# A change to a kernel

A Trainium2 kernel in Tile. Each change is traced through the code before it is run; then its result is given, and at the end why.

## The kernel

This version passes the check below. Parts that the changes do not touch are left out, as marked.

~~~python
import math
from contextlib import ExitStack
import concourse.bass as bass
import concourse.tile as tile
from concourse import mybir
from concourse._compat import with_exitstack
from concourse.masks import make_identity
F32 = mybir.dt.float32
BF16 = mybir.dt.bfloat16
I32 = mybir.dt.int32
AF = mybir.ActivationFunctionType
ALU = mybir.AluOpType
AX = mybir.AxisListType
PSUM = bass.MemoryType.PSUM
DRAM = bass.MemoryType.DRAM
P = 128
GN = 4
GE = 4
AHEAD = 3
TI = 18
TO = 17
UE = 9
EPS = 1e-5
SLOPE = 0.2
TOP_K = 2
CAPACITY_FACTOR = 1.25
@with_exitstack
def gnn_ffn_kernel(ctx: ExitStack, tc: tile.TileContext, x, src, dst, W, att_src, att_dst, bias,
                   g_gamma, g_beta, Wr, br, W1, b1, W2, b2, f_gamma, f_beta, out):
    nc = tc.nc
    N, D = x.shape
    E = src.shape[0]
    H, C = att_src.shape
    HC = H * C
    NX, _, F = W1.shape
    KD = D // P
    KF = F // P
    KH = HC // P
    C1 = C + 1
    MW = H * C1
    TW = MW + H
    NT = -(-N // P)
    NA = (NT + 1) * P
    groups = [list(range(t, min(t + GN, NT))) for t in range(0, NT, GN)]
    def rows(t):
        return min(P, N - t * P)
    ctx.enter_context(tc.manual_schedule())
    keep = ctx.enter_context(tc.tile_pool(name="keep", bufs=1))
    dram = ctx.enter_context(tc.tile_pool(name="dram", bufs=1, space=DRAM))
    table = dram.tile([N, TW], F32, name="table")
    target = dram.tile([N, 2 * H], F32, name="target")
    x1 = dram.tile([N, D], F32, name="x1")
    x1b = dram.tile([N, D], F32, name="x1b")
    acc = [dram.tile([NA, MW], F32, name=f"acc{i}") for i in range(2)]
    both = [dram.tile([D, N], F32, name=f"both{i}") for i in range(2)]
    def node_rows(t2d, ts, w):
        full = [t for t in ts if rows(t) == P]
        got = []
        if full:
            a = t2d[full[0] * P:(full[-1] + 1) * P, 0:w]
            got.append((P, 0, len(full), a.rearrange("(c p) d -> p c d", p=P)))
        if len(full) < len(ts):
            t = ts[-1]
            a = t2d[t * P:t * P + rows(t), 0:w]
            got.append((rows(t), len(full), len(ts), a.rearrange("(c p) d -> p c d", c=1)))
        return got
    def spans(ts):
        full = [t for t in ts if rows(t) == P]
        got = [(P, 0, len(full))] if full else []
        if len(full) < len(ts):
            got.append((rows(ts[-1]), len(full), len(ts)))
        return got
    def across(v, n):
        return bass.AP(tensor=v.tensor, offset=v.offset, ap=[[0, P], [1, n]])
    first = ExitStack()
    once = first.enter_context(tc.tile_pool(name="once", bufs=1))
    early = ExitStack()
    pa1 = early.enter_context(tc.tile_pool(name="pa1", bufs=1))
    W_sb = pa1.tile([P, KD, HC], F32, name="W_sb")
    nc.scalar.dma_start(W_sb, W.rearrange("(k p) f -> p k f", p=P))
    att_c = pa1.tile([P, 2, KH], F32, name="att_c")
    for s, att in enumerate((att_src, att_dst)):
        with nc.allow_non_contiguous_dma(reason="one value of each row"):
            nc.scalar.dma_start(att_c[:, s, :], bass.AP(tensor=att.tensor, offset=att.offset,
                                                        ap=[[1, P], [P, KH]]))
    def load_rows(pool, name, of, ts, bufs):
        got = pool.tile([P, GN, D], F32, name=name, bufs=bufs)
        for r, c0, c1, a in node_rows(of, ts, D):
            nc.sync.dma_start(got[:r, c0:c1, :], a)
        return got
    pa = early.enter_context(tc.tile_pool(name="pa", bufs=3))
    xg = {i: load_rows(pa, "xa", x, ts, 5) for i, ts in enumerate(groups[:4])}
    CE = -(-E // P)
    CE += -CE % 16
    NC_ = -(-E // CE)
    last_n = E - (NC_ - 1) * CE
    FAR = 2 * N + 2 * P
    drow_i = pa1.tile([P, CE], I32, name="drow_i")
    nc.gpsimd.memset(drow_i, FAR)
    srow_i = pa1.tile([P, CE], I32, name="srow_i")
# ... lines 101 to 110 left out
    ends_i = pa1.tile([P, 4], I32, name="ends_i")
# ... lines 112 to 121 left out
    for name, v in (("bias", bias), ("gg", g_gamma), ("gb", g_beta), ("fg", f_gamma), ("fb", f_beta)):
        vec[name] = keep.tile([P, D], F32, name=f"v_{name}")
        nc.sync.dma_start(vec[name], across(v, D))
    Wr_sb = keep.tile([P, KD, NX], F32, name="Wr_sb")
    nc.sync.dma_start(Wr_sb, Wr.rearrange("(k p) e -> p k e", p=P))
    br_sb = keep.tile([1, NX], F32, name="br_sb")
    nc.sync.dma_start(br_sb, br.rearrange("(o e) -> o e", o=1))
    b1_sb = keep.tile([NX, F], F32, name="b1_sb")
    nc.sync.dma_start(b1_sb, b1)
    b2_sb = keep.tile([NX, D], F32, name="b2_sb")
    nc.sync.dma_start(b2_sb, b2)
    ident = keep.tile([P, P], F32, name="ident")
    make_identity(nc, ident)
    i_pj = once.tile([P, P], I32, name="i_pj")
    nc.gpsimd.iota(i_pj, pattern=[[1, P]], base=0, channel_multiplier=-1)
    i_p = keep.tile([P, 1], I32, name="i_p")
    nc.gpsimd.iota(i_p, pattern=[[1, 1]], base=0, channel_multiplier=1)
    pcol = keep.tile([P, 1], F32, name="pcol")
    nc.vector.tensor_copy(pcol, i_p)
    eps = keep.tile([P, 1], F32, name="eps")
    nc.vector.memset(eps, EPS)
    ones_c = keep.tile([P, 1], F32, name="ones_c")
    nc.vector.memset(ones_c, 1.0)
    ones_r = keep.tile([1, P], F32, name="ones_r")
    nc.vector.memset(ones_r, 1.0)
    guess = keep.tile([1, TOP_K, NX], F32, name="guess")
    nc.vector.memset(guess, 0.0)
    earlier = keep.tile([1, NX, NX], F32, name="earlier")
    number = keep.tile([1, NX], F32, name="number")
    w1s = keep.tile([P, TOP_K, KD, F], F32, name="w1s")
    w2s = keep.tile([P, TOP_K, KF, D], F32, name="w2s")
    b1c = keep.tile([P, KF, TOP_K], F32, name="b1c")
    b2c = keep.tile([P, KD, TOP_K], F32, name="b2c")
    chosen = keep.tile([1, TOP_K + 1, NX], F32, name="chosen")
    def moments(pool, mv, ts, get):
        bn = pool.tile([P, GN, 6], F32, name="bn")
        for j, t in enumerate(ts):
            r = rows(t)
            nc.vector.bn_stats(bn[:r, j, :], get(j, r))
            nc.vector.bn_aggr(mv[:r, j, :], bn[:r, j, :])
    def inverse_std(pool, rstd, mv, ts):
        std = pool.tile([P, GN], F32, name="std")
        for r, c0, c1 in spans(ts):
            nc.scalar.activation(std[:r, c0:c1], mv[:r, c0:c1, 1], AF.Sqrt, bias=eps[:r])
            nc.vector.reciprocal(rstd[:r, c0:c1], std[:r, c0:c1])
    def norm_stats(pool, mv, rstd, ts, get):
        moments(pool, mv, ts, get)
        inverse_std(pool, rstd, mv, ts)
    ad_all = pa1.tile([P, NT, 2 * H], F32, name="ad_all")
    nc.gpsimd.memset(ad_all[:, NT - 1, :], 0.0)
    tg_all = once.tile([P, NT, 2 * H], F32, name="tg_all")
    t3_all = once.tile([P, NT, 6 * H + 1], BF16, name="t3_all")
    prow = once.tile([P, 1], F32, name="prow")
    nc.vector.tensor_scalar(prow, pcol, 1.0, None, op0=ALU.add)
    nc.gpsimd.tensor_copy(t3_all[:, :, 6 * H], prow.to_broadcast([P, NT]))
    psa = early.enter_context(tc.tile_pool(name="psa", bufs=2, space=PSUM))
    attbd = pa1.tile([P, KH, 2 * H], F32, name="attbd")
# ... lines 179 to 182 left out
    part = pa1.tile([P, P], F32, name="part")
    nc.vector.memset(part, 1.0 / D)
    p_m = psa.tile([P, 2, D], F32, name="pT")
# ... lines 186 to 189 left out
    WT = pa1.tile([P, KH, D], F32, name="WT")
    for k in range(KH):
        pw = psa.tile([P, 2, D], F32, name="pT")
# ... lines 193 to 195 left out
    WE = pa1.tile([P, KD, HC + 2 * H], F32, name="WE")
    nc.vector.tensor_copy(WE[:, :, :HC], W_sb)
    for d in range(KD):
        pw = psa.tile([P, 2, D], F32, name="pT")
# ... lines 200 to 202 left out
        nc.vector.tensor_copy(WE[:, d, HC:], pw[:, 0, :2 * H])
    pairs = [list(range(t, min(t + 2, NT))) for t in range(0, NT, 2)]
    PG = GN // 2
    tbs, xTs, stats = {}, {}, {}
    def row_stats(q):
        if q >= len(pairs):
            return
        g, ts = q // PG, groups[q // PG]
        if q % PG == 0:
            if g not in xg:
                xg[g] = load_rows(pa, "xa", x, ts, 5)
            stats[g] = (pa.tile([P, GN, 2], F32, name="mv", bufs=4),
                        pa.tile([P, GN], F32, name="rstd", bufs=4))
        mv = stats[g][0]
        bn = pa.tile([P, 2, 6], F32, name="bn")
        for i, t in enumerate(pairs[q]):
            r, j = rows(t), t % GN
            nc.vector.bn_stats(bn[:r, i, :], xg[g][:r, j, :])
            nc.vector.bn_aggr(mv[:r, j, :], bn[:r, i, :])
    def deviations(q):
        if 0 <= q < len(pairs) and pairs[q][-1] == groups[q // PG][-1]:
            mv, rstd = stats[q // PG]
            inverse_std(pa, rstd, mv, groups[q // PG])
    def transposed(q):
        if q >= len(pairs):
            return
        g = q // PG
        pT = psa.tile([P, 2, D], F32, name="pT")
        for i, t in enumerate(pairs[q]):
            r, j = rows(t), t % GN
            for d in range(KD):
                nc.tensor.transpose(pT[:, i, d * P:d * P + r], xg[g][:r, j, d * P:(d + 1) * P],
                                    ident[:r, :r])
        xTs[q] = pa.tile([P, 2, KD, P], F32, name="xT")
        pv = pT.rearrange("p i (d q) -> p i d q", d=KD)
        for r, c0, c1 in spans(pairs[q]):
            nc.scalar.copy(xTs[q][:, c0:c1, :, :r], pv[:, c0:c1, :, :r])
        if pairs[q][-1] == groups[g][-1]:
            del xg[g]
            if g + 5 < len(groups):
                xg[g + 5] = load_rows(pa, "xa", x, groups[g + 5], 5)
    def products(q):
        g, ts = q // PG, groups[q // PG]
        if q % PG == 0:
            tbs[g] = pa.tile([P, GN, TW], F32, name="tb")
        tb = tbs[g]
        ph = psa.tile([P, 2, 512], F32, name="ph")
        xT = xTs.pop(q)
        for i, t in enumerate(pairs[q]):
            r = rows(t)
            for d in range(KD):
                nc.tensor.matmul(ph[:r, i, :HC + 2 * H], xT[:, i, d, :r], WE[:, d, :],
                                 start=(d == 0), stop=(d == KD - 1))
        t0 = pairs[q][0]
        j0 = t0 % GN
        rstd = stats[g][1]
        for i, t in enumerate(pairs[q]):
            r, j = rows(t), t % GN
            nc.scalar.mul(tb[:r, j, :MW].rearrange("p (h c) -> p h c", h=H)[:, :, :C],
                          ph[:r, i, :HC].rearrange("p (h c) -> p h c", h=H), rstd[:r, j:j + 1])
            nc.scalar.mul(ad_all[:r, t, :], ph[:r, i, HC:HC + 2 * H], rstd[:r, j:j + 1])
        if pairs[q][-1] == ts[-1]:
            for r, c0, c1 in spans(ts):
                nc.gpsimd.memset(
                    tb[:r, c0:c1, :MW].rearrange("p t (h c) -> p t h c", h=H)[:, :, :, C], 1.0)
                nc.gpsimd.tensor_copy(tb[:r, c0:c1, MW:],
                                      ad_all[:r, ts[0] + c0:ts[0] + c1, :H])
            for r, c0, c1, a in node_rows(table, ts, TW):
                nc.sync.dma_start(a, tb[:r, c0:c1, :])
            del tbs[g], stats[g]
    def target_values(t0, t1):
        n = t1 - t0
        tg = tg_all[:, t0:t1, :]
        z = pa.tile([P, n, H], F32, name="z", bufs=1)
# ... lines 277 to 280 left out
        for i in range(3):
            part = t3_all[:, t0:t1, 2 * H * i:2 * H * (i + 1)]
            nc.vector.tensor_copy(part, left)
            if i < 2:
                rest = pa.tile([P, n, 2 * H], F32, name=f"rest{i}", bufs=1)
                nc.vector.tensor_sub(rest, left, part)
                left = rest
    def tables(others):
        steps = len(pairs)
        transposed(0)
        for q in range(4):
            row_stats(q)
            deviations(q - 1)
        done = 0
        for q in range(steps):
            deviations(q + 3)
            transposed(q + 1)
            products(q)
            row_stats(q + 4)
            next(others, None)
            at = pairs[q][0]
            if at - done >= NT // 3 and steps - q > 4:
                target_values(done, at)
                done = at
        for _ in others:
            pass
        target_values(done, NT)
    stat = keep.tile([P, NT, 3], F32, name="stat")
    mean = keep.tile([1, D], F32, name="mean")
    sm0 = keep.tile([1, D + 1], F32, name="sm0")
    def node_tiles(pool, ts, *sources):
        a = [pool.tile([P, GN, MW], F32, name=f"a{i}") for i in range(len(sources))]
        for a_s, a_d in zip(a, sources):
            for r, c0, c1, a_r in node_rows(a_d, ts, MW):
                nc.sync.dma_start(a_s[:r, c0:c1, :], a_r)
        xc = pool.tile([P, GN, D + 1], F32, name="xc")
        for r, c0, c1, a_r in node_rows(x, ts, D):
            nc.sync.dma_start(xc[:r, c0:c1, :D], a_r)
        return *a, xc
    def nodes(pool, pm, a0, xc, ts, parts=((0, NT),), pool1=None):
        t0 = ts[0]
        den = pool.tile([P, GN, H], F32, name="den")
# ... lines 323 to 327 left out
        o = (pool1 or pool).tile([P, GN, D], F32, name="o")
        ob = (pool1 or pool).tile([P, GN, D], F32, name="ob")
# ... lines 330 to 338 left out
        mv = pool.tile([P, GN, 2], F32, name="mvc")
        moments(pool, mv, ts, lambda j, r: ob[:r, j, :])
        yield
        rstd = pool.tile([P, GN], F32, name="rstdc")
        off = pool.tile([P, GN], F32, name="offc")
        inverse_std(pool, rstd, mv, ts)
        for r, c0, c1 in spans(ts):
            nc.vector.scalar_tensor_tensor(off[:r, c0:c1], mv[:r, c0:c1, 0], -1.0,
                                           rstd[:r, c0:c1], op0=ALU.mult, op1=ALU.mult)
        for j, t in enumerate(ts):
            r = rows(t)
            nc.scalar.activation(o[:r, j, :], ob[:r, j, :], AF.Identity, bias=off[:r, j:j + 1],
                                 scale=rstd[:r, j:j + 1])
        yield
        for r, c0, c1 in spans(ts):
# ... lines 354 to 359 left out
        mv2 = pool.tile([P, GN, 2], F32, name="mv2")
# ... lines 361 to 366 left out
        rstd2 = pool.tile([P, GN], F32, name="rstd2")
        inverse_std(pool, rstd2, mv2, ts)
        for r, c0, c1 in spans(ts):
# ... lines 370 to 372 left out
            nc.vector.scalar_tensor_tensor(stat[:r, t0 + c0:t0 + c1, 2], mv2[:r, c0:c1, 0], -1.0,
                                           rstd2[:r, c0:c1], op0=ALU.mult, op1=ALU.mult)
        for j, t in enumerate(ts):
            r = rows(t)
            nc.tensor.matmul(pm[-1], stat[:r, t, 1:2], xc[:r, j, :],
# ... lines 378 to 381 left out
        if t0 < parts[-1][0]:
            yield
            with_beta((pool1 or pool).tile([P, GN, D], F32, name="xb"), xc, ts)
    def with_beta(xb, xc, ts):
        for r, c0, c1 in spans(ts):
            nc.vector.tensor_add(xb[:r, c0:c1, :], xc[:r, c0:c1, :D],
                                 vec["fb"][:r, None, :].to_broadcast([r, c1 - c0, D]))
        for r, c0, c1, a in node_rows(x1b, ts, D):
            nc.sync.dma_start(a, xb[:r, c0:c1, :])
    def row_mean(to, sm, n):
        nc.vector.tensor_scalar(to, sm[:, :D], sm[:, D:], 1.0 / n, op0=ALU.subtract, op1=ALU.mult)
    def logits(p, pool, m, name):
# ... lines 394 to 397 left out
        mean_c = pool.tile([P, KD], F32, name=f"mean_c{name}")
# ... lines 399 to 405 left out
        lg = pool.tile([1, NX], F32, name=f"lg{name}")
        nc.vector.tensor_add(lg, p_lg, br_sb)
        return lg
    def best(pool, v, oh, name):
        vj = v[:, None, :].to_broadcast([1, NX, NX])
        ve = v[:, :, None].to_broadcast([1, NX, NX])
        gt, same, tied, ahead = (pool.tile([1, NX, NX], F32, name=f"{n}{name}")
# ... lines 413 to 418 left out
        rank = pool.tile([1, NX], F32, name=f"rank{name}")
# ... lines 420 to 422 left out
    CT = TI * P
    tiles_of = [TO] * (NT - 1) + [TI]
    src_c = once.tile([P, TI, NT], I32, name="src_c")
    wrow_d = dram.tile([NT, CT], BF16, name="wrow_d")
    jrow = once.tile([P, P], F32, name="jrow")
    in_order = once.tile([1, 1], I32, name="in_order")
    BITS = (N - 1).bit_length()
    assert BITS + 7 <= 24
    pq = early.enter_context(tc.tile_pool(name="pq", bufs=1))
    psq = early.enter_context(tc.tile_pool(name="psq", bufs=1, space=PSUM))
    def stretches():
        i_ej = pq.tile([1, NX, NX], I32, name="i_ej")
        nc.gpsimd.iota(i_ej, pattern=[[-1, NX], [1, NX]], base=0, channel_multiplier=0)
        i_e = pq.tile([1, NX], I32, name="i_e")
        nc.gpsimd.iota(i_e, pattern=[[1, NX]], base=0, channel_multiplier=0)
        p_few = psq.tile([P, 8], F32, name="p_few")
# ... lines 439 to 441 left out
        yield
        first_of = pq.tile([P, NT], I32, name="first_of")
        nc.gpsimd.iota(first_of, pattern=[[P, NT]], base=0, channel_multiplier=0)
        first_f = pq.tile([P, NT], F32, name="first_f")
        nc.vector.tensor_copy(first_f, first_of)
        tcol = pq.tile([P, 1], F32, name="tcol")
        nc.vector.tensor_scalar(tcol, pcol, float(P), None, op0=ALU.mult)
        yield
        ends = pq.tile([P, 4], F32, name="ends")
        nc.vector.tensor_copy(ends, ends_i)
        under = pq.tile([P, NT], F32, name="under")
        nc.vector.tensor_scalar(under, first_f, ends[:, 0:1], None, op0=ALU.is_lt)
        bound = pq.tile([P, 1], F32, name="bound")
        nc.vector.tensor_reduce(bound, under, AX.X, ALU.add)
        nc.vector.tensor_scalar(bound, bound, float(P), None, op0=ALU.mult)
        yield
        less = pq.tile([P, CE], F32, name="less")
        nc.vector.tensor_scalar(less, drow_i, bound, None, op0=ALU.is_lt)
        yield
        n_less = pq.tile([P, 1], F32, name="n_less")
        nc.vector.tensor_reduce(n_less, less, AX.X, ALU.add)
        yield
        here = pq.tile([P, NT], F32, name="here")
        nc.vector.tensor_scalar(here, first_f, bound, n_less, op0=ALU.is_equal, op1=ALU.mult)
        past = pq.tile([P, NT], F32, name="past")
        nc.vector.tensor_scalar(past, first_f, ends[:, 3:4], None, op0=ALU.is_gt)
        nc.vector.scalar_tensor_tensor(here, past, float(CE), here, op0=ALU.mult, op1=ALU.max)
        yield
# ... lines 470 to 473 left out
        start_i = pq.tile([P, 1], I32, name="start_i")
        nc.vector.tensor_scalar(start_i[:NT], p_first[:NT], float(E - CT), None, op0=ALU.min)
        drow2 = pq.tile([P, CT], I32, name="drow2")
        srow2 = pq.tile([P, CT], I32, name="srow2")
# ... lines 478 to 482 left out
        column = pq.tile([P, CT], I32, name="column")
        nc.gpsimd.iota(column, pattern=[[1, CT]], base=0, channel_multiplier=0)
        by_tile = pq.tile([P, 6], F32, name="by_tile")
        first_c, edges_c, nodes_c, rest_c, half_c, mid_c = (by_tile[:NT, i:i + 1] for i in range(6))
        after = pq.tile([P, 1], F32, name="after")
# ... lines 488 to 493 left out
        nc.vector.tensor_scalar(nodes_c, tcol[:NT], -1.0, float(N), op0=ALU.mult, op1=ALU.add)
        nc.vector.tensor_scalar(nodes_c, nodes_c, float(P), None, op0=ALU.min)
        nc.vector.tensor_sub(rest_c, edges_c, nodes_c)
        nc.vector.tensor_scalar(half_c, rest_c, -0.5, 0.5, op0=ALU.mult, op1=ALU.add)
# ... lines 498 to 500 left out
        bad = pq.tile([P, 4], F32, name="bad")
        reach = pq.tile([P, 1], F32, name="reach")
# ... lines 503 to 510 left out
        loop = pq.tile([P, CE], F32, name="loop")
# ... lines 512 to 521 left out
        place = pq.tile([P, CT], F32, name="place")
# ... lines 523 to 525 left out
        above = pq.tile([P, CT], I32, name="above")
        nc.vector.tensor_scalar(above[:NT], place[:NT], float(P - 1), float(1 << BITS),
                                op0=ALU.min, op1=ALU.mult)
        yield
        packed = pq.tile([P, CT], I32, name="packed")
        nc.vector.tensor_tensor(packed[:NT], above[:NT], srow2[:NT], ALU.add)
        yield
        for b in range(7):
# ... lines 534 to 536 left out
            nc.vector.copy_predicated(packed[:NT, :CT - step], above[:NT, step:],
                                      packed[:NT, step:])
            yield
        srow = pq.tile([P, CT], F32, name="srow")
        nc.gpsimd.tensor_copy(srow[:NT], packed[:NT])
        nc.scalar.activation(place[:NT], column[:NT], AF.Square, bias=mid_c)
        none = pq.tile([P, CT], I32, name="none")
# ... lines 544 to 548 left out
        wrow_b = pq.tile([P, CT], BF16, name="wrow_b")
# ... lines 550 to 552 left out
        for k0 in range(0, TI, 4):
            n = min(4, TI - k0)
            p_t = psq.tile([P, 4, P], F32, name="p_t")
            for k in range(n):
# ... lines 557 to 562 left out
        badt = pq.tile([P, 2], F32, name="badt")
        room = pq.tile([P, 1], F32, name="room")
# ... lines 565 to 574 left out
        counts = pq.tile([1, 6], F32, name="counts")
        nc.vector.tensor_copy(counts, p_bad)
        nc.vector.tensor_scalar(counts[:, 3:4], counts[:, 3:4], float(N), None, op0=ALU.not_equal)
        n_bad = pq.tile([1, 1], F32, name="n_bad")
# ... lines 579 to 582 left out
    ewc = keep.tile([P, 3 * TOP_K], F32, name="ewc")
    hit = keep.tile([1, 1], I32, name="hit")
    def route(pool, p0):
        def row(name, *shape):
            return pool.tile([1, *shape], F32, name=f"r_{name}", bufs=1)
        lg = yield from logits(p0, pool, mean, "")
        def softmax(v, name):
            mx, sh, ex, sm, rc, res = (row(f"{name}{i}", n)
                                       for i, n in enumerate((1, NX, NX, 1, 1, NX)))
            nc.vector.tensor_reduce(mx, v, AX.X, ALU.max)
            nc.vector.tensor_scalar(sh, v, mx, None, op0=ALU.subtract)
            yield
            nc.scalar.activation(ex, sh, AF.Exp)
            yield
            nc.vector.tensor_reduce(sm, ex, AX.X, ALU.add)
            nc.vector.reciprocal(rc, sm)
            nc.vector.tensor_scalar(res, ex, rc, None, op0=ALU.mult)
            return res
# ... lines 601 to 606 left out
        sc = row("sc", NX)
        nc.vector.tensor_scalar(sc, il, capacity, 1.0, op0=ALU.mult, op1=ALU.min)
        rs = row("rs", NX)
        nc.vector.tensor_mul(rs, rw, sc)
# ... lines 611 to 647 left out
    def by_tiles():
        AH = 2
        V = 6 * H + 1
        units = [(t, k0, min(UE, tiles_of[t] - k0)) for t in range(NT)
                 for k0 in range(0, tiles_of[t], UE)]
        with tc.tile_pool(name="pe", bufs=1) as pe, \
                tc.tile_pool(name="pcw", bufs=2) as pcw, tc.tile_pool(name="pco", bufs=1) as pco, \
                tc.tile_pool(name="psh", bufs=3, space=PSUM) as psh, \
                ExitStack() as st:
            of_edges = ExitStack()
            psc = of_edges.enter_context(tc.tile_pool(name="psc", bufs=1, space=PSUM))
            pw = of_edges.enter_context(tc.tile_pool(name="pw", bufs=2))
            pwg = of_edges.enter_context(tc.tile_pool(name="pwg", bufs=AH + 2))
            psa2 = of_edges.enter_context(tc.tile_pool(name="psa2", bufs=2, space=PSUM))
            psw = of_edges.enter_context(tc.tile_pool(name="psw", bufs=2, space=PSUM))
            pm = [psc.tile([1, D + 1], F32, name="pm")]
            LATE = groups[-2][0]
            parts = ((0, GN), (GN, LATE), (LATE, NT))
            got, wb, ohT, oh, ad, ms, po, group = {}, {}, {}, {}, {}, {}, {}, {}
            def gather(u):
                t, k0, n = u
                got[u] = pwg.tile([P, UE, TW], F32, name="rows_w")
                for k in range(n):
                    nc.gpsimd.indirect_dma_start(
                        out=got[u][:, k, :], out_offset=None, in_=table,
                        in_offset=bass.IndirectOffsetOnAxis(ap=src_c[:, k0 + k, t:t + 1], axis=0))
            def is_last(u):
                return u[1] + u[2] == tiles_of[u[0]]
            def tile_rows(t):
                if t < NT:
                    wb[t] = pw.tile([P, CT], BF16, name="wb")
                    c = tiles_of[t] * P
                    nc.sync.dma_start(wb[t][:, :c], wrow_d[t:t + 1, :c].to_broadcast([P, c]))
            def across_rows(u):
                t, k0, n = u
                ohT[u] = pw.tile([P, UE * P], BF16, name="ohT", bufs=3)
                nc.vector.tensor_scalar(ohT[u][:, :n * P], wb[t][:, k0 * P:(k0 + n) * P], pcol,
                                        None, op0=ALU.is_equal)
                if is_last(u):
                    del wb[t]
                    tile_rows(t + 2)
            def targets(u):
                t, k0, n = u
                ad[u] = psa2.tile([P, UE * (V + H)], F32, name="ad")
                for k in range(n):
                    nc.tensor.matmul(ad[u][:, k * V:(k + 1) * V], ohT[u][:, k * P:(k + 1) * P],
                                     t3_all[:, t, :], start=True, stop=True)
                del ohT[u]
            def values(u):
                return ad[u][:, :u[2] * V].rearrange("p (k v) -> p k v", v=V)
            def edge_weights(u):
                return ad[u][:, UE * V:UE * V + u[2] * H].rearrange("p (k h) -> p k h", h=H)
            def weights(u):
                n = u[2]
                rs, av = got[u][:, :n], values(u)
                adv = pw.tile([P, UE, 2 * H], F32, name="adv")[:, :n]
                nc.vector.tensor_reduce(
                    adv, av[:, :, :6 * H].rearrange("p k (s v) -> p k v s", s=3), AX.X, ALU.add)
                z, z2, z3 = (pw.tile([P, UE, H], F32, name=name)[:, :n]
                             for name in ("zw", "z2w", "z3w"))
                nc.vector.tensor_add(z, rs[:, :, MW:], adv[:, :, :H])
                nc.vector.scalar_tensor_tensor(z2, z, SLOPE, z, op0=ALU.mult, op1=ALU.max)
                nc.vector.tensor_sub(z3, z2, adv[:, :, H:])
                nc.scalar.activation(edge_weights(u), z3, AF.Exp)
            def edge_rows(u):
                n = u[2]
                oh[u] = pw.tile([P, UE, P], F32, name="oh")
                nc.vector.tensor_tensor(oh[u][:, :n], jrow[:, None, :].to_broadcast([P, n, P]),
                                        values(u)[:, :, 6 * H:].to_broadcast([P, n, P]),
                                        ALU.is_equal)
            def messages(u):
                n = u[2]
                ms[u] = pw.tile([P, UE, MW], F32, name="ms")
                nc.vector.tensor_tensor(
                    ms[u][:, :n].rearrange("p t (h c) -> p t h c", h=H),
                    got.pop(u)[:, :n, :MW].rearrange("p t (h c) -> p t h c", h=H),
                    edge_weights(u)[:, :, :, None].to_broadcast([P, n, H, C1]), ALU.mult)
                del ad[u]
            def sums(u):
                t, k0, n = u
                if k0 == 0:
                    po[t] = psw.tile([P, MW], F32, name="po_w")
                m, e = ms.pop(u), oh.pop(u)
                for k in range(n):
                    nc.tensor.matmul(po[t], e[:, k, :], m[:, k, :], start=(k0 + k == 0),
                                     stop=(k0 + k == tiles_of[t] - 1))
            def node_sums(t):
                j, r = t % GN, rows(t)
                a0 = group[t // GN][0]
                nc.vector.scalar_tensor_tensor(a0[:r, j, :], a0[:r, j, :], 2.0, po.pop(t)[:r],
                                               op0=ALU.mult, op1=ALU.add)
            def likely():
                nc.vector.tensor_copy(sm0, pm[-1])
                mean0 = pe.tile([1, D], F32, name="mean0")
                row_mean(mean0, sm0, GN * P)
                p = psh.tile([P, GN * P], F32, name="ph_e")
# ... lines 744 to 747 left out
                prod = pe.tile([1, TOP_K, NX], F32, name="prod_l")
                for k in range(TOP_K):
                    nc.vector.tensor_mul(prod[:, k, :], guess[:, k, :], number)
                which = pe.tile([1, TOP_K], F32, name="which")
                nc.vector.tensor_reduce(which, prod, AX.X, ALU.add)
                which_i = pe.tile([1, TOP_K], I32, name="which_i")
# ... lines 754 to 765 left out
            def experts(g):
                ts = groups[g]
                xe = load_rows(pe, "xe", x1, ts, 1)
                yield
                for j, t in enumerate(ts):
                    r = rows(t)
                    nc.scalar.activation(xe[:r, j, :], xe[:r, j, :], AF.Identity,
# ... lines 773 to 776 left out
                for d in range(KD):
                    pT.append(psh.tile([P, GN * P], F32, name="ph_e"))
                    for j, t in enumerate(ts):
                        r = rows(t)
                        nc.tensor.transpose(pT[d][:, j * P:j * P + r],
                                            xe[:r, j, d * P:(d + 1) * P], ident[:r, :r])
                yield
                xT = pe.tile([P, KD, GN * P], F32, name="xT_e", bufs=2)
                for d in range(KD):
                    nc.scalar.copy(xT[:, d, :n], pT[d][:, :n])
                hT = pe.tile([P, TOP_K * KF, GN * P], F32, name="hT_e")
                ph = {}
                def hidden(m):
                    k, c = divmod(m, KF)
                    ph[m] = psh.tile([P, GN * P], F32, name="ph_e")
                    for d in range(KD):
                        nc.tensor.matmul(ph[m][:, :n], w1s[:, k, d, c * P:(c + 1) * P],
                                         xT[:, d, :n], start=(d == 0), stop=(d == KD - 1))
                def gelu(m):
                    k, c = divmod(m, KF)
                    nc.scalar.activation(hT[:, m, :n], ph.pop(m)[:, :n], AF.Gelu,
                                         bias=b1c[:, c, k:k + 1])
# ... lines 799 to 804 left out
                for k in range(TOP_K):
                    y = pe.tile([P, KD, GN * P], F32, name=f"y{k}_e")
                    for d in range(KD):
                        py = psh.tile([P, GN * P], F32, name="ph_e")
# ... lines 809 to 816 left out
            def further(chains):
                return [c for c in chains if next(c, chains) is None]
            U = len(units)
# ... lines 820 to 827 left out
            EG = 7
            begun, free_at = 0, 0
            def forward(n):
# ... lines 831 to 837 left out
                if (sought is not None and sought not in running and free_at <= n <= U - 12
                        and begun < len(groups) and begun not in waiting
                        and begun not in with_nodes):
                    running.append(experts(begun))
                    begun, free_at = begun + 1, n + EG
            late = []
            waiting = set(range(len(groups)))
            for n in range(U + 2):
                if n + AH < U:
# ... lines 847 to 875 left out
            sm = pe.tile([1, D + 1], F32, name="sm")
            nc.vector.tensor_add(sm, sm0, pm[-1])
            of_edges.close()
            pf = st.enter_context(tc.tile_pool(name="pf", bufs=1))
            take = slots(pf)
            psm = st.enter_context(tc.tile_pool(name="psm", bufs=5, space=PSUM))
            ahead = [final_loads(take, i) for i in range(SLOTS)]
            pm.append(psm.tile([P, 2, D], F32, name="mix").rearrange("p a c -> p (a c)")[:1, :D + 1])
# ... lines 884 to 888 left out
            warm = pe.tile([P, 1], F32, name="warm")
# ... lines 890 to 892 left out
            p_r = psm.tile([P, 2, D], F32, name="mix")
            for _ in route(pe, p_r.rearrange("p a c -> p (a c)")):
                pass
            def others():
                for name, (xc, ts) in zip(("xb", "ob"), late):
                    with_beta(pco.tile([P, GN, D], F32, name=name), xc, ts)
                chains, g, n = [], begun, 0
                while chains or g < len(groups):
                    if g < len(groups) and n % EG == 0:
                        chains.append(experts(g))
                        g += 1
                    chains = further(chains)
                    n += 1
                    yield
# ... lines 907 to 911 left out
    def by_scatter():
        with tc.tile_pool(name="pb1", bufs=1) as pb1, tc.tile_pool(name="pbg", bufs=AHEAD + 2) as pbg, \
                tc.tile_pool(name="pb", bufs=2) as pb, \
                tc.tile_pool(name="pss", bufs=2, space=PSUM) as pss, \
                tc.tile_pool(name="pso", bufs=4, space=PSUM) as pso:
# ... lines 917 to 920 left out
            zero = pb1.tile([P, 9 * MW], F32, name="zero")
            nc.gpsimd.memset(zero, 0.0)
            acc1 = acc[1].rearrange("(p k) d -> p (k d)", p=P)
            for k in range(0, per, 9):
                n = min(9, per - k) * MW
                nc.scalar.dma_start(acc1[:, k * MW:k * MW + n], zero[:, :n])
            nc.scalar.dma_start(acc[0][N:N + P, :], zero[:, :MW])
            for ts in groups:
                tc0 = pb.tile([P, GN, MW], F32, name="tc0")
# ... lines 930 to 933 left out
            before = pb1.tile([P, P], F32, name="before")
            nc.vector.tensor_scalar(before, i_pj, 0.0, None, op0=ALU.is_lt)
            spare = pb1.tile([P, 1], F32, name="spare")
            nc.vector.tensor_scalar(spare, pcol, float(N), None, op0=ALU.add)
            TM = E // P
            ET = E - TM * P
            TA = TM + (1 if ET else 0)
            src_i = pb1.tile([P, TA], I32, name="src_g")
            dst_i = pb1.tile([P, TA], I32, name="dst_g")
# ... lines 943 to 947 left out
            dst_f = pb1.tile([P, TA], F32, name="dst_f")
            to_spare = pb1.tile([P, TA], F32, name="to_spare")
            for r, c0, c1 in ((P, 0, TM), (ET, TM, TA)):
                if r and c1 > c0:
                    nc.vector.tensor_copy(dst_f[:r, c0:c1], dst_i[:r, c0:c1])
                    nc.vector.tensor_scalar(to_spare[:r, c0:c1], dst_f[:r, c0:c1], -1.0, spare[:r],
                                            op0=ALU.mult, op1=ALU.add)
            egroups = [(P, list(range(t, min(t + GE, TM)))) for t in range(0, TM, GE)]
            if ET:
                egroups.append((ET, [TM]))
            got = {}
            def gather(g, k):
                r, ts = egroups[g]
                if k >= len(ts):
                    return
                if k == 0:
                    got[g] = (pbg.tile([P, GE, TW], F32, name="rows_s"),
                              pbg.tile([P, GE, 2 * H], F32, name="rows_t"))
                for to, table_, idx in ((got[g][0], table, src_i), (got[g][1], target, dst_i)):
                    nc.gpsimd.indirect_dma_start(
                        out=to[:r, k, :], out_offset=None, in_=table_,
                        in_offset=bass.IndirectOffsetOnAxis(ap=idx[:r, ts[k]:ts[k] + 1], axis=0))
            eq, where = {}, {}
            def equal_targets(g):
                r, ts = egroups[g]
                n, t0 = len(ts), ts[0]
                ps = pss.tile([P, GE, P], F32, name="ps")
                for k, t in enumerate(ts):
                    nc.tensor.transpose(ps[:, k, :r], dst_f[:r, t:t + 1].to_broadcast([r, P]),
                                        ident[:r, :r])
                eq[g] = pb.tile([P, GE, P], F32, name="eq", bufs=3)
# ... lines 979 to 981 left out
                eb = pb.tile([P, GE, P], F32, name="eb")
                nc.vector.tensor_tensor(eb[:r, :n, :r], eq[g][:r, :n, :r],
                                        before[:r, None, :r].to_broadcast([r, n, r]), ALU.mult)
                cnt = pb.tile([P, GE], F32, name="cnt")
                nc.vector.tensor_reduce(cnt[:r, :n], eb[:r, :n, :r], AX.X, ALU.add)
                off = pb.tile([P, GE], F32, name="off")
                nc.vector.scalar_tensor_tensor(off[:r, :n], cnt[:r, :n], 0.0,
                                               to_spare[:r, t0:t0 + n], op0=ALU.is_gt, op1=ALU.mult)
                where[g] = pb.tile([P, GE], I32, name="where", bufs=3)
                nc.vector.tensor_tensor(where[g][:r, :n], off[:r, :n], dst_f[:r, t0:t0 + n], ALU.add)
            sums = {}
            def messages(g):
                r, ts = egroups[g]
                n = len(ts)
                rs, rt = got.pop(g)
                z = pb.tile([P, GE, H], F32, name="ze")
                nc.vector.tensor_add(z[:r, :n], rs[:r, :n, MW:], rt[:r, :n, :H])
                z2 = pb.tile([P, GE, H], F32, name="z2")
                nc.vector.scalar_tensor_tensor(z2[:r, :n], z[:r, :n], SLOPE, z[:r, :n],
                                               op0=ALU.mult, op1=ALU.max)
                z3 = pb.tile([P, GE, H], F32, name="z3")
                nc.vector.tensor_sub(z3[:r, :n], z2[:r, :n], rt[:r, :n, H:])
                pe = pb.tile([P, GE, H], F32, name="pe")
                nc.scalar.activation(pe[:r, :n], z3[:r, :n], AF.Exp)
                ms = pb.tile([P, GE, MW], F32, name="ms")
# ... lines 1007 to 1010 left out
                sums[g] = pb.tile([P, GE, MW], F32, name="sums", bufs=3)
                e = eq.pop(g)
                for k in range(n):
                    po = pso.tile([P, MW], F32, name="po")
                    nc.tensor.matmul(po[:r], e[:r, k, :r], ms[:r, k, :], start=True, stop=True)
                    nc.scalar.copy(sums[g][:r, k, :], po[:r])
            def scatter(g, k):
                r, ts = egroups[g]
                if k >= len(ts):
                    return
                nc.gpsimd.indirect_dma_start(
                    out=acc[ts[k] % 2],
                    out_offset=bass.IndirectOffsetOnAxis(ap=where[g][:r, k:k + 1], axis=0),
                    in_=sums[g][:r, k, :], in_offset=None, compute_op=ALU.add)
            for g in range(min(AHEAD, len(egroups))):
                for k in range(GE):
                    gather(g, k)
            equal_targets(0)
            for g in range(len(egroups)):
                messages(g)
                if g + 1 < len(egroups):
                    equal_targets(g + 1)
                for k in range(GE):
                    if g + AHEAD < len(egroups):
                        gather(g + AHEAD, k)
                    scatter(g, k)
                del sums[g], where[g]
        with tc.tile_pool(name="pgc", bufs=2) as pgc, \
                tc.tile_pool(name="psg", bufs=1, space=PSUM) as psc:
            pm = psc.tile([1, D + 1], F32, name="pm")
# ... lines 1041 to 1046 left out
            sm = pgc.tile([1, D + 1], F32, name="sm")
            nc.vector.tensor_copy(sm, pm)
            row_mean(mean, sm, N)
            for _ in route(pgc, psc.tile([P, D], F32, name="p_r")):
                pass
        with tc.tile_pool(name="pg1", bufs=1) as pg1, tc.tile_pool(name="pgf", bufs=1) as pgf, \
                tc.tile_pool(name="psgh", bufs=3, space=PSUM) as psgh, \
                tc.tile_pool(name="psgm", bufs=5, space=PSUM) as psgm:
            general(pg1, slots(pgf), psgh, psgm)
    SLOTS = 7
    MIXED = 16
    def slots(pool):
        whole = pool.tile([P, 3, SLOTS, GN, D], F32, name="whole")
        taken = [0, 0, 0]
        def take(kind):
            taken[kind] += 1
            return whole[:, kind, taken[kind] % SLOTS]
        return take
    def fill(to, of, ts):
        for r, c0, c1, a in node_rows(of, ts, D):
            nc.sync.dma_start(to[:r, c0:c1, :], a)
        return to
    def both_rows(k, ts):
        c0 = ts[0] * P
        return both[k].rearrange("(d p) n -> p d n", p=P)[:, :, c0:c0 + sum(rows(t) for t in ts)]
    def general(pr, take, psh, psm):
        p_oh = psm.tile([P, 2, D], F32, name="mix")
# ... lines 1074 to 1076 left out
        ohc = pr.tile([NX, TOP_K + 1], F32, name="ohc")
        nc.vector.tensor_copy(ohc, p_oh[:NX, 0, :TOP_K + 1])
        wdc = pr.tile([NX, P], F32, name="wdc")
        nc.vector.tensor_copy(wdc, ohc[:, TOP_K:].to_broadcast([NX, P]))
        nc.tensor.matmul(p_oh[:, 1, :D], wdc, b2_sb, start=True, stop=True)
        b2w = pr.tile([P, D], F32, name="b2w")
        nc.vector.tensor_copy(b2w, p_oh[:, 1, :D])
        for w_s, w_d, kn in ((w1s, W1, KD), (w2s, W2, KF)):
            flat = w_d.rearrange("e r c -> (e r) c")
            for k in range(TOP_K):
                at = pr.tile([P, 1], F32, name="at")
                nc.vector.scalar_tensor_tensor(at, ewc[:, k:k + 1], float(kn * P), pcol,
                                               op0=ALU.mult, op1=ALU.add)
                for c in range(kn):
                    ix = pr.tile([P, 1], I32, name="ix")
# ... lines 1092 to 1098 left out
        p_b1 = psm.tile([P, 2, D], F32, name="mix")
# ... lines 1100 to 1104 left out
        def tokens(i):
            ts = groups[i]
            xd = fill(take(2), x1, ts)
            xf = take(0)
            for j, t in enumerate(ts):
                r = rows(t)
                nc.vector.tensor_scalar(xf[:r, j, :], xd[:r, j, :], stat[:r, t, 0:1],
# ... lines 1112 to 1114 left out
            for d in range(KD):
                pT = psm.tile([P, 2, D], F32, name="mix").rearrange("p a c -> p (a c)")
                for j, t in enumerate(ts):
                    r = rows(t)
                    nc.tensor.transpose(pT[:, j * P:j * P + r], xf[:r, j, d * P:(d + 1) * P],
# ... lines 1120 to 1127 left out
        for i, ts in enumerate(groups):
# ... lines 1129 to 1131 left out
            for k in range(TOP_K):
                for c in range(KF):
                    m = k * KF + c
                    ph = psh.tile([P, GN * P], F32, name="ph_e")
# ... lines 1136 to 1138 left out
                    nc.scalar.activation(hT[m // 2][:, m % 2, :n], ph[:, :n], AF.Gelu,
                                         bias=b1c[:, c, k:k + 1])
            if i + 1 < len(groups):
                tokens(i + 1)
            y = take(0)
            for j, t in enumerate(ts):
                r = rows(t)
                py = psh.tile([P, GN * P], F32, name="ph_e")
# ... lines 1147 to 1151 left out
            mv = pr.tile([P, GN, 2], F32, name="mvg")
            rstd = pr.tile([P, GN], F32, name="rstdg")
            norm_stats(pr, mv, rstd, ts, lambda j, r: y[:r, j, :])
            yn = take(0)
            for j, t in enumerate(ts):
# ... lines 1157 to 1168 left out
    def final_loads(take, i):
        if i >= len(groups):
            return None
        ts = groups[i]
        n = sum(rows(t) for t in ts)
        got = [take(k) for k in range(TOP_K)]
        for k in range(TOP_K):
            nc.sync.dma_start(wide(got[k])[:, :, :n], both_rows(k, ts))
        return *got, fill(take(TOP_K), x1b, ts)
    def wide(piece):
        return piece.rearrange("p (d a) c -> p d (a c)", d=KD)
    def weighted_sums(pe, take, psm, ahead, others):
        NG = len(groups)
        held = dict(enumerate(ahead))
        ps, mvs = {}, {}
        by = pe.tile([P, TOP_K, P], F32, name="by")
# ... lines 1185 to 1187 left out
        def scaled(i):
            if i < MIXED:
                n = sum(rows(t) for t in groups[i])
                u = wide(held[i][0])[:, :, :n]
                nc.scalar.mul(u, u, ewc[:, 2 * TOP_K:2 * TOP_K + 1])
        def weighed(i):
            if i < MIXED:
                n = sum(rows(t) for t in groups[i])
                u, v = (wide(piece)[:, :, :n] for piece in held[i][:2])
                nc.vector.scalar_tensor_tensor(v, v, ewc[:, 2 * TOP_K + 1:], u,
                                               op0=ALU.mult, op1=ALU.add)
        def transposed(i):
            if i >= NG:
                return
            u, v = (wide(piece) for piece in held[i][:2])
            ps[i] = [psm.tile([P, 2, D], F32, name="mix") for _ in range(0, len(groups[i]), 2)]
            for j, t in enumerate(groups[i]):
                r = rows(t)
                for d in range(KD):
                    to = ps[i][j // 2][:r, j % 2, d * P:(d + 1) * P]
                    c = slice(j * P, j * P + r)
                    if i < MIXED:
                        nc.tensor.transpose(to, v[:, d, c], ident)
                    else:
                        for k, of in enumerate((u, v)):
                            nc.tensor.matmul(to, of[:, d, c], by[:, k, :], start=(k == 0),
                                             stop=(k == TOP_K - 1))
        def statistics(i):
            if i >= NG:
                return
            mvs[i] = pe.tile([P, GN, 2], F32, name="mvf", bufs=3)
            moments(pe, mvs[i], groups[i], lambda j, r: ps[i][j // 2][:r, j % 2, :])
        def normed(i):
            p, mv = ps[i], mvs.pop(i)
            rstd, off = (pe.tile([P, GN], F32, name=name, bufs=3) for name in ("rstdf", "offf"))
            inverse_std(pe, rstd, mv, groups[i])
            for r, c0, c1 in spans(groups[i]):
                nc.vector.scalar_tensor_tensor(off[:r, c0:c1], mv[:r, c0:c1, 0], -1.0,
                                               rstd[:r, c0:c1], op0=ALU.mult, op1=ALU.mult)
            for j, t in enumerate(groups[i]):
                r = rows(t)
                nc.scalar.activation(p[j // 2][:r, j % 2, :], p[j // 2][:r, j % 2, :], AF.Identity,
                                     bias=off[:r, j:j + 1], scale=rstd[:r, j:j + 1])
        def stored(i):
            s, _, xb = held.pop(i)
            p = ps.pop(i)
            for r, c0, c1 in spans(groups[i]):
                for c in range(c0, c1, 2):
                    e = min(c + 2, c1)
                    nc.vector.tensor_mul(s[:r, c:e, :], p[c // 2][:r, c % 2:c % 2 + e - c, :],
                                         vec["fg"][:r, None, :].to_broadcast([r, e - c, D]))
                nc.vector.tensor_add(s[:r, c0:c1, :], s[:r, c0:c1, :], xb[:r, c0:c1, :])
            for r, c0, c1, a in node_rows(out, groups[i], D):
                nc.sync.dma_start(a, s[:r, c0:c1, :])
# ... lines 1242 to 1265 left out
_INS = ['x', 'src', 'dst', 'L0_gnn_W', 'L0_gnn_att_src', 'L0_gnn_att_dst', 'L0_gnn_bias',
        'L0_gnn_ln_gamma', 'L0_gnn_ln_beta', 'L0_ffn_Wr', 'L0_ffn_br', 'L0_ffn_W1', 'L0_ffn_b1',
        'L0_ffn_W2', 'L0_ffn_b2', 'L0_ffn_gamma', 'L0_ffn_beta']
def kernel(**inputs):
# ... lines 1270 to 1276 left out
    for name in _INS:
        a = _np.ascontiguousarray(inputs[name])
        arrays[f"in_{name}_dram"] = a
        args.append(nc.dram_tensor(f"in_{name}_dram", a.shape, _mybir.dt.from_np(a.dtype), kind="ExternalInput").ap())
    shape = arrays["in_x_dram"].shape
    args.append(nc.dram_tensor("out_0_dram", shape, _mybir.dt.float32, kind="ExternalOutput").ap())
# ... lines 1283 to 1287 left out
~~~

## The check

Each version is built for the chip and then run in the instruction-level simulator with its race detector on. The run must end, and the outputs must be finite and agree with the reference within bounds. A version can fail by a data race, a semaphore race, a deadlock, NaN or inf, wrong values, a read of memory that it has not written, or a refusal by the build. The simulator fills memory that was never written with NaN and refuses most reads of bytes that still belong to an earlier tile. Tile gives a tile its slot at its first write; tiles of one tag take their slots in the order in which the code first writes them, while other ready work may be reordered; a deadlock over slots is found when the kernel is built.

## Change 1, to the kernel above

~~~diff
--- before.py
+++ after.py
@@ -89,7 +89,8 @@
             nc.sync.dma_start(got[:r, c0:c1, :], a)
         return got
     pa = early.enter_context(tc.tile_pool(name="pa", bufs=3))
-    xg = {i: load_rows(pa, "xa", x, ts, 5) for i, ts in enumerate(groups[:4])}
+    XG = 6
+    xg = {i: load_rows(pa, "xa", x, ts, XG) for i, ts in enumerate(groups[:5])}
     CE = -(-E // P)
     CE += -CE % 16
     NC_ = -(-E // CE)
@@ -210,9 +211,9 @@
         g, ts = q // PG, groups[q // PG]
         if q % PG == 0:
             if g not in xg:
-                xg[g] = load_rows(pa, "xa", x, ts, 5)
-            stats[g] = (pa.tile([P, GN, 2], F32, name="mv", bufs=4),
-                        pa.tile([P, GN], F32, name="rstd", bufs=4))
+                xg[g] = load_rows(pa, "xa", x, ts, XG)
+            stats[g] = (pa.tile([P, GN, 2], F32, name="mv", bufs=5),
+                        pa.tile([P, GN], F32, name="rstd", bufs=5))
         mv = stats[g][0]
         bn = pa.tile([P, 2, 6], F32, name="bn")
         for i, t in enumerate(pairs[q]):
@@ -239,8 +240,8 @@
             nc.scalar.copy(xTs[q][:, c0:c1, :, :r], pv[:, c0:c1, :, :r])
         if pairs[q][-1] == groups[g][-1]:
             del xg[g]
-            if g + 5 < len(groups):
-                xg[g + 5] = load_rows(pa, "xa", x, groups[g + 5], 5)
+            if g + XG < len(groups):
+                xg[g + 5] = load_rows(pa, "xa", x, groups[g + XG], XG)
     def products(q):
         g, ts = q // PG, groups[q // PG]
         if q % PG == 0:
@@ -288,15 +289,15 @@
     def tables(others):
         steps = len(pairs)
         transposed(0)
-        for q in range(4):
+        for q in range(6):
             row_stats(q)
-            deviations(q - 1)
+            deviations(q - 2)
         done = 0
         for q in range(steps):
-            deviations(q + 3)
+            deviations(q + 4)
             transposed(q + 1)
             products(q)
-            row_stats(q + 4)
+            row_stats(q + 6)
             next(others, None)
             at = pairs[q][0]
             if at - done >= NT // 3 and steps - q > 4:
@@ -439,7 +440,6 @@
         nc.vector.tensor_scalar(jrow, i_pj, prow, None, op0=ALU.add)
         nc.vector.tensor_scalar(earlier, i_ej, 0.0, None, op0=ALU.is_lt)
         nc.vector.tensor_copy(number, i_e)
-        yield
         first_of = pq.tile([P, NT], I32, name="first_of")
         nc.gpsimd.iota(first_of, pattern=[[P, NT]], base=0, channel_multiplier=0)
         first_f = pq.tile([P, NT], F32, name="first_f")
@@ -454,10 +454,8 @@
         bound = pq.tile([P, 1], F32, name="bound")
         nc.vector.tensor_reduce(bound, under, AX.X, ALU.add)
         nc.vector.tensor_scalar(bound, bound, float(P), None, op0=ALU.mult)
-        yield
         less = pq.tile([P, CE], F32, name="less")
         nc.vector.tensor_scalar(less, drow_i, bound, None, op0=ALU.is_lt)
-        yield
         n_less = pq.tile([P, 1], F32, name="n_less")
         nc.vector.tensor_reduce(n_less, less, AX.X, ALU.add)
         yield
@@ -466,7 +464,6 @@
         past = pq.tile([P, NT], F32, name="past")
         nc.vector.tensor_scalar(past, first_f, ends[:, 3:4], None, op0=ALU.is_gt)
         nc.vector.scalar_tensor_tensor(here, past, float(CE), here, op0=ALU.mult, op1=ALU.max)
-        yield
         p_first, p_next, p_bad = p_few[:, 0:1], p_few[:, 1:2], p_few[:1, 2:8]
         nc.tensor.matmul(p_first[:NT], here, ones_c, start=True, stop=True)
         nc.tensor.matmul(p_next[:NT - 1], here[:, 1:], ones_c, start=True, stop=True)
@@ -534,6 +531,7 @@
             step = 1 << b
             nc.vector.tensor_scalar(above[:NT], packed[:NT], 1 << (BITS + b), None,
                                     op0=ALU.bitwise_and)
+            yield
             nc.vector.copy_predicated(packed[:NT, :CT - step], above[:NT, step:],
                                       packed[:NT, step:])
             yield
~~~

### Trace

1. The diff, hunk by hunk.
 - Prologue: `XG = 6`; tag `xa` goes from 5 to 6 slots, and `groups[:5]` are preloaded as keys 0..4.
 - `row_stats`: its fallback load uses `XG`; `mv` and `rstd` go from 4 to 5 slots.
 - `transposed`: the guard becomes `g + XG < len(groups)`, the store is `xg[g + 5]`, and the source is `groups[g + XG]`.
 - `tables`: `row_stats` runs 6 pairs ahead, and `deviations` runs q-2 in the prologue and q+4 in the loop.
 - `stretches`: four `yield`s go and one is added between `above` and `copy_predicated`. Tags in `pq` and `psq` are unchanged.

2. Does the prologue of `tables` compute statistics before they are used? With PG = 2, q = 0..5 runs `row_stats` for groups 0, 1, 2 and `deviations(-2..3)`. Pairs 1 and 3 end groups 0 and 1, so `inverse_std` runs for them after pairs 1 and 3 have written `mv`. The loop then gives `deviations(4)`, `deviations(5)` and so on. At trip q, `row_stats` has covered up to q+5, so pair q+4 is done. No pair is skipped: 3 is followed by 4. At the end, `0 <= q < len(pairs)` and the early returns stop the overrun.

3. Are five `mv`/`rstd` slots enough? `stats[g]` is created when q+6 = 2g, at trip 2g-6, after `products(2g-6)`. The slot belonged to group g-5, last read in `products(2(g-5)+1)` = `products(2g-9)`. That is three trips earlier, so the slot's last reader comes before its new first write in program order. The old count of 4 would need `products(2g-7)`, also earlier, so 5 is not tight.

4. Are six `xa` slots enough? First writes come in the order groups 0..4, then the load made in `transposed(1)` (trip 0), which takes the sixth slot. The seventh allocation comes in `transposed(3)`, at trip 2, and takes the slot of group 0. Its last readers are the transposes of pair 1, already issued. Each later load follows the final transposes of the tile it displaces. No cycle over slots appears. Growth of `xa` is one tile of 4*D*4 bytes per partition; the whole sum cannot be formed, because N is not printed.

5. Which rows does each key hold? The lines are `if g + XG < len(groups):` and `xg[g + 5] = load_rows(pa, "xa", x, groups[g + XG], XG)`.
 - Trip 0, `transposed(1)`, g = 0: key 5 receives `groups[6]`.
 - Trip 2, `transposed(3)`, g = 1: key 6 receives `groups[7]`.
 - Generally key k receives `groups[k + 1]` for k from 5 to len-2.

 Could the fallback correct it? `row_stats(10)` comes at trip 4 and tests `if g not in xg` with g = 5. Key 5 was set at trip 0, so the test is false and nothing is reloaded. Group 5 therefore takes its statistics and its transposes from the rows of group 6.

6. Where does that go? `products(10)` multiplies these rows by `WE` and writes `tb`, and `node_rows(table, ts, TW)` stores them with ts = `groups[5]`. So the rows of group 5 in `table` hold the features of group 6, and `ad_all` is shifted likewise. No printed line rewrites them. If execution reaches the comparison, the messages of nearly all nodes from group 5 on are wrong. This needs at least 7 groups; `MIXED = 16` with the branch `i < MIXED` else, and `SLOTS = 7`, speak for more than 16.

7. What happens at the last wrong key? Let L = len(groups). At g = L-7, g + 6 = L-1 and key L-2 receives `groups[L-1]`. The load goes through `node_rows`, which writes only the columns and rows of that group: `got[:r, c0:c1, :]`. The readers use the shape of group L-2, four full tiles: `nc.vector.bn_stats(bn[:r, i, :], xg[g][:r, j, :])` with r = 128 and j = 0..3. If the last group is short of 4 full tiles, the remainder of the tile is never written under this tile.

8. Is the last group short? N is not printed. Several lines treat the last tile as partial: `nc.gpsimd.memset(ad_all[:, NT - 1, :], 0.0)` clears only the last tile, which is needed only where `ad_all[:r, t, :]` leaves rows r..127 unwritten; `tiles_of = [TO] * (NT - 1) + [TI]` singles it out; `nodes_c` takes the minimum of N - 128t and 128. The memset runs on every build, which is strong but not conclusive evidence that N is not a multiple of 128. As an illustration, N = 10000 gives NT = 79, L = 20, a last group of 3 tiles and 16 rows in the last one. Then key 18 holds tiles 76..78, while tile 75's position j = 3 is read with nothing written, and position 2 has only partitions 0..15.

9. What do those bytes hold? With L = 20, that load is the 19th allocation of `xa` (five plus g = 0..13), in a slot that has rotated through earlier groups. The unwritten bytes still belong to an earlier tile. The first reader is `row_stats(36)`, whose j = 0 and 1 are full here; `row_stats(37)` reads j = 2 over 128 partitions and meets stale bytes. The simulator refuses that read, before any output is compared.

10. Does the final key recover? At g = L-6 the guard fails and no key L-1 is set, so `row_stats` for group L-1 takes the fallback and loads its own rows. Only keys 5..L-2 are wrong.

11. Do the `stretches` hunks break an order? The generator is advanced by `next(others, None)` and drained by `for _ in others: pass`. The removed `yield`s carry no semaphore wait; dependences follow tile accesses, and Tile adds the waits. `less` still follows `bound`, `n_less` follows `less`, and `p_first` follows `here`. The added `yield` puts other work between the write of `above` and `copy_predicated`; both tiles are in `pq`, written by this generator alone in the printed lines. What calls `tables` is left out. Nothing here fails.

12. Weighing. The key mismatch is certain given more than six groups. It yields wrong table rows on every schedule. If the last group is partial, which the memset of the last tile suggests, group L-2 also reads bytes of its tile that no load wrote, and the run is refused there before the outputs are compared. If N were a multiple of 512, the same fault would end as wrong values. The forecast is a refused read of stale bytes in `row_stats` of the last but one group, with wrong values as the alternative.

Verdict before the run: it reads memory that it has not written, or goes out of bounds (chance of passing: 3 in 100).

### Result

The version read memory that it had not written, or went out of bounds.

~~~text
RuntimeError: Attempt to read data for sbuf tensor xa_1368 (id: 265) accessed memory that's potentially conflicting with
  - xa_999 (line 87, id: 205)
~~~

## Trying a fix

Steps 5, 7 and 9 found this fault. The message's `xa_1368` is the short tile misfiled by `xg[g + 5]`, and `xa_999` is likely an earlier owner of its slot. Key and rows must agree; preloading `groups[:XG]` also supplies key 5, keeping loads in group order.

~~~diff
--- before.py
+++ after.py
@@ -91,5 +91,5 @@
     pa = early.enter_context(tc.tile_pool(name="pa", bufs=3))
     XG = 6
-    xg = {i: load_rows(pa, "xa", x, ts, XG) for i, ts in enumerate(groups[:5])}
+    xg = {i: load_rows(pa, "xa", x, ts, XG) for i, ts in enumerate(groups[:XG])}
     CE = -(-E // P)
     CE += -CE % 16
@@ -242,5 +242,5 @@
             del xg[g]
             if g + XG < len(groups):
-                xg[g + 5] = load_rows(pa, "xa", x, groups[g + XG], XG)
+                xg[g + XG] = load_rows(pa, "xa", x, groups[g + XG], XG)
     def products(q):
         g, ts = q // PG, groups[q // PG]
~~~

Six preloads fill the six `xa` slots. Each `transposed` that ends group g then loads group g + 6 under its own key, after the last reader of group g, so every read meets rows of its own group. The slot count and space stay as in the version that built. The risk left is a fault that the refused read hid, perhaps in `stretches`; its printed dependences stay intact, so passing is likely. Chance of passing: 93 in 100.

The patched version passed the check.

The run confirms that matching key and rows, with six groups preloaded, ends the refusal and gives right values; the patched version was not run on a chip. The patch cures the fault, adds no order, and keeps the sixth slot and the distance of six. No run tested the key hunk without the preload hunk. With `groups[:5]` kept, the fallback in `row_stats` would load group 5 only after groups 6 to 8. Given enough groups, the load of group 11 in `transposed(11)` would then come up for the slot of group 5, after that group's transposes in program order. By the code, keeping `groups[:5]` and setting guard, key and source all to 5 is another mend; it was not run.

## Why change 1 failed

The deciding rule, from the code, is that the tile under key k must hold `groups[k]`, because `if g not in xg` tests only whether the key is present and never which rows it holds. In the original kernel guard, key and source all used 5.

A chip would be harmed by the code alone: rows of groups 5 to L-2 (L groups) in `table` would come from the wrong nodes, and stale rows would enter group L-2's statistics. Not run.

The trace in hindsight. The forecast was right. Step 5 decided it by running the key and the source separately and testing the fallback; steps 7 and 9 carried it to the partial tile and the refusal. Recounted: for L = 20, key 18 is filled at g = 13, the 19th `xa` load, and `row_stats(37)` reads j = 2 and 3.

Step 8's N = 10000 was an illustration, and step 6's more than 16 groups an inference. The message settles the doubt in step 8: the last group is short. The wrong `table` rows of step 6 never came to a comparison in the failing run, since the refusal came first, although the code stores those of the early groups well before group L-2's statistics; the patched version does not have them, since its key matches its source. Step 11 rested partly on left-out lines of `stretches`; those edits stay in the patched version, which passed.

To carry over. When a prefetch distance becomes a named constant, check that guard, dictionary key, source index and preloaded range all moved together, and follow the trip that loads the short last group to whoever reads it as a full one.
